# A change to a kernel

A Trainium2 kernel in raw Bass. Each change is traced through the code before it is run; then its result is given, and at the end why.

## The inputs

From the reference program:

~~~python
kernel_name = 'mk_vit_tower_d1_tok_img1024_r4_3ddd13'
~~~

The reference program's inputs, by name, type and shape:

~~~text
x: float32 [16, 3, 256, 256]
L0_tok_scharr: float32 [2, 1, 3, 3]
L0_attn_gamma: float32 [256]
L0_attn_beta: float32 [256]
L0_attn_LR: float32 [64]
L0_attn_LI: float32 [64]
L0_attn_CR: float32 [256, 64]
L0_attn_CI: float32 [256, 64]
L0_attn_D: float32 [256]
L0_ffn_w_gate: float32 [1024, 256]
L0_ffn_w_up: float32 [1024, 256]
L0_ffn_w_down: float32 [256, 1024]
~~~

## The kernel

This version passes the check below. Parts that the changes do not touch are left out, as marked.

~~~python
import math
from contextlib import ExitStack
from itertools import islice
import concourse.bass as bass
import numpy as np
from concourse import mybir
def build_vit_block(nc, x, scharr, gamma, beta, lam_re, lam_im, c_re, c_im, d_skip, w_gate, w_up, w_down, out):
    fp32, fp16, bf16, i32 = mybir.dt.float32, mybir.dt.float16, mybir.dt.bfloat16, mybir.dt.int32
    ALU, ACT, AX = mybir.AluOpType, mybir.ActivationFunctionType, mybir.AxisListType
    B, CH, L, H = x.shape
    P = 128
    S2 = L // P
    N = lam_re.shape[0]
    INNER = w_gate.shape[0]
    KC = H // P
    IC = INNER // P
    HI = INNER // 2
# ... lines 18 to 20 left out
    CLIP = 1e-5
    QMAX = 127.0
    MAGIC = 1.5 * 2.0 ** 23
# ... lines 24 to 28 left out
    UG = 4
    NU = B // 2 * S2
    NUG = NU // UG
    GS, PS = 4, 3
    CG = 16
    CR = 2
    assert H == CR * P
# ... lines 36 to 46 stand in the diff
    EXP_C = [1.0 / math.factorial(i) for i in range(9)]
    TWO_PI = 2 * math.pi
    PI_A = 6.28125
# ... lines 50 to 56 stand in the diff
        def sb(name, shape, dt):
            return ctx.enter_context(nc.sbuf_tensor(name, shape, dt))
        def sem(name):
            return ctx.enter_context(nc.semaphore(name))
        psum = ctx.enter_context(nc.psum_tensor("psum", [P, 8, 512], fp32))
        bank = [psum[:, i, :] for i in range(8)]
        h = sb("h", [P, NT, H], fp32)
        zhi = sb("zhi", [P, NT, H], fp16)
        zlo = sb("zlo", [P, NT, H], fp16)
# ... lines 66 to 75 left out
        WN = IC * H
        raw = (raw0[:, :], img[:, 0:WN], img[:, WN:2 * WN])
# ... lines 78 to 82 left out
        toe_slot = [m.bitcast(fp16).rearrange("p (j l c e) -> p j l c e", l=P, c=CR, e=2) for m in slot32]
        GPN, BN = PS * 4 * (H + 2) // 2, 6 * P
        mixed = sb("mixed", [P, GPN + BN + 3 * P], fp32)
        gparts = mixed[:, 0:GPN].bitcast(fp16).rearrange("p (u e b w) -> p u e b w", u=PS, e=2, b=2)
# ... lines 87 to 93 stand in the diff
                img[:, 2 * WN:5 * WN // 2].bitcast(bf16), img[:, 5 * WN // 2:3 * WN].bitcast(bf16))
        pT = mixed[:, 0:INNER].bitcast(bf16).rearrange("p (a o t) -> p a o t", a=2, o=IC)
# ... lines 96 to 106 stand in the diff
        wmean = sb("wmean", [P, 3], fp32)
        winv = sb("winv", [P, 3], fp32)
# ... lines 109 to 111 left out
        F = sb("F", [P, 14, 2 * FINE], fp32)
        FI = sb("FI", [P, 2 * FINE], i32)
        work = toe[:, :]
        basis, basis_sum, basis_tmp = (work[:, i * L:(i + 1) * L] for i in range(3))
# ... lines 116 to 129 stand in the diff
        mv = sb("mv", [P, 8], fp32)
        nr = sb("nr", [P, 3, 8], fp32)
# ... lines 132 to 142 left out
        s_small = sem("s_small")
# ... lines 144 to 147 left out
        s_fill = sem("s_fill")
        s_sel = sem("s_sel")
# ... lines 150 to 156 left out
        s_wtot = sem("s_wtot")
        s_tern = sem("s_tern")
        s_wT = sem("s_wT")
        s_wTs = sem("s_wTs")
# ... lines 161 to 173 left out
        s_kpair = sem("s_kpair")
# ... lines 175 to 183 left out
        s_abs = sem("s_abs")
        s_h = sem("s_h")
        s_st = sem("s_st")
        s_nr = sem("s_nr")
# ... lines 188 to 199 stand in the diff
        s_std = sem("s_std")
# ... lines 201 to 220 left out
        s_y = sem("s_y")
# ... lines 222 to 228 stand in the diff
            def __init__(self, eng, s, per_round, rnd):
                self.eng, self.s, self.per, self.rnd, self.n = eng, s, per_round, rnd, 0
# ... lines 231 to 255 left out
        def pair_at(m):
            g, j = divmod(m, UG)
            return g, j % 2, 2 * (j // 2), B * (j % 2) + UG * g + 2 * (j // 2)
        def low_gray_done(eng, u):
            if u < POOL_LOW:
# ... lines 261 to 282 stand in the diff
            weights = (w_gate, w_up, w_down)
            def load_unit(u):
                if u >= UG:
                    sp.wait_ge(s_gray, u - UG + 1)
# ... lines 287 to 291 left out
            def load_small():
# ... lines 293 to 300 stand in the diff
                sp.dma_start(d_b[:, :], d_skip.rearrange("(a n) -> a n", a=1).broadcast_to((P, H))).then_inc(s_small, 16)
            def load_weights(i):
                if i:
                    sp.wait_ge(s_gray, NU)
                dst = raw[i].rearrange("p (o n) -> p o n", n=weights[i].shape[1])
                sp.dma_start(dst, weights[i].rearrange("(o p) n -> p o n", p=P)).then_inc(s_raw[i], 16)
            def patch(g, s):
                sp.wait_ge(s_h, UG * g + 3 + s)
                row = (P - 1) * (1 - s)
                sp.dma_start(h[row:row + 1, B * s + 4 * g:B * s + 4 * g + 4, :],
                             seam_rows[s:s + 1, 4 * g:4 * g + 4, :]).then_inc(s_patch[S2 * g + s], 16)
            def load_toeplitz(i):
                if i == TS - 2:
                    sp.wait_ge(s_h, NU)
# ... lines 315 to 328 stand in the diff
            load_seam()
# ... lines 330 to 346 left out
            for i in range(TS):
                load_toeplitz(i)
                if i == 1:
                    for s in range(S2):
# ... lines 351 to 357 stand in the diff
                s, b = divmod(n, B)
                sp.dma_start(out[b, s * P:(s + 1) * P, :], h[:, n, :]).then_inc(s_store, 16)
            sp.wait_ge(s_store, 16 * NT)
# ... lines 361 to 383 stand in the diff
            def tt(dst, p, q, op):
                link(pool.tensor_tensor(dst, p, q, op=op))
# ... lines 386 to 414 left out
            def modes():
# ... lines 416 to 430 left out
                yield from exponential(mag, arg, kk, rr, tmp, FI[:, :])
# ... lines 432 to 437 stand in the diff
                tt(ei, mag, sine, ALU.mult)
                ts(xr, er[:, 1:2], -1.0, None, ALU.add)
# ... lines 440 to 470 left out
            def low_gray(u):
                pool.wait_ge(s_ghi, u + 1)
                pool.tensor_tensor(gparts[:, u % PS, 1, :, 1:H + 1], gray[:, u % GS], gparts[:, u % PS, 0, :, 1:H + 1],
                                   op=ALU.subtract).then_inc(s_glo_late, 1)
# ... lines 475 to 485 stand in the diff
            for k in range(NU + 4):
                if POOL_LOW <= k + 1 < NU:
# ... lines 488 to 494 left out
                if 0 <= g < NUG - 1 and c < 2:
                    low_parts(UG * g + 2 * c)
# ... lines 497 to 512 stand in the diff
                n = GT * r + i
# ... lines 514 to 544 left out
        def _(act):
            def red(u):
# ... lines 547 to 549 left out
                nc.scalar.activation(gray[:, u % GS], img_u[:, u % UG, :, 0, :], ACT.Copy, scale=GRAY[0] * XS).then_inc(s_red, 1)
# ... lines 551 to 557 stand in the diff
            def magnitudes(u):
# ... lines 559 to 561 left out
                nc.scalar.activation(maps[:, u % 2].rearrange("p o b w -> p o (b w)"), psum[:, 2 * (u % 2):2 * (u % 2) + 2, :],
                                     ACT.Abs, scale=1.0 / (XS * BS)).then_inc(s_abs, 1)
# ... lines 564 to 580 stand in the diff
                                     accum_out=wsum[:, i:i + 1]).then_inc(s_wsum, 1)
            def weight_back(i):
                for k in range(KC):
                    act.wait_ge(s_wT, KC * i + k + 1)
                    src = bank[2 + k].bitcast(bf16)
                    if i < 2:
                        nc.scalar.activation((wgT, wuT)[i][:, k, :], src, ACT.Copy).then_inc(s_wTs, 1)
                    else:
                        nc.scalar.activation(wdT[:, :, k * P:(k + 1) * P], src.rearrange("p (o n) -> p o n", n=P),
                                             ACT.Copy).then_inc(s_wTs, 1)
# ... lines 591 to 593 left out
            for k in range(TAIL):
# ... lines 595 to 600 left out
                if k == 3:
# ... lines 602 to 616 stand in the diff
                if c % GT == 0:
# ... lines 618 to 673 left out
        def _(pe):
            T = nc.tensor
            def edges(u):
# ... lines 677 to 681 left out
                for o in range(2):
                    dst = bank[2 * (u % 2) + o]
                    for dx in range(3):
                        for i, (bp, gp) in enumerate(((0, 0), (0, 1), (1, 0))):
# ... lines 686 to 718 stand in the diff
                    last.then_inc(s_wT, 1)
            def filter_products():
# ... lines 721 to 727 stand in the diff
                last.then_inc(s_K, 1)
            def largest_tap():
                pe.wait_ge(s_kmax, 1)
                T.transpose(bank[7][0:1, 0:P], ksc[:, 0:1], ident32[:, :]).then_inc(s_kmT, 1)
                pe.wait_ge(s_krow, 1)
                T.matmul(bank[7][:, 256:257], ones[0:1, 0:P], ksc[0:1, 1:2], start=True, stop=True).then_inc(s_kbc, 1)
            for k in range(TAIL):
                if k < NU:
                    edges(k)
                if k == 2:
# ... lines 738 to 779 stand in the diff
                if from_start(r, c, 1):
                    pe.wait_ge(s_xTs, n)
                for k in range(KC):
                    last = T.transpose(bank[4][:, 64 * k:64 * k + 64].bitcast(fp16), xq[:, c % 2, k * P:(k + 1) * P], ident16[:, :])
# ... lines 784 to 795 left out
            def p_transpose(r, c):
# ... lines 797 to 800 left out
                for o in range(IC):
                    last = T.transpose(bank[5][:, 64 * o:64 * o + 64].bitcast(fp16), pq[:, c % 2, o * P:(o + 1) * P], ident16[:, :])
                last.then_inc(s_pT, 1)
            def down(r, c):
                n = GT * r + c
                pe.wait_ge(s_pTs, n + 1)
# ... lines 807 to 813 stand in the diff
            def step(r, c, tiles_left=True):
                if from_start(r, c, LAG):
                    p_transpose(r, c - LAG)
                if from_start(r, c, 1) and (tiles_left or c == 0):
# ... lines 818 to 826 stand in the diff
                step(0, c)
            with pe.Fori(1, NT // GT) as r:
# ... lines 829 to 833 left out
        def _(dve):
            V = nc.vector
# ... lines 836 to 838 left out
            for dy in range(3):
                for o in range(2):
                    for dx in range(3):
                        m = band[:, 3 * o + dx, :]
                        tap = taps[:, 9 * o + 3 * dy + dx:9 * o + 3 * dy + dx + 1]
                        if dy == 0:
                            ins = V.tensor_scalar(m, shift[:, 0, :], tap, None, ALU.mult)
                        else:
                            ins = V.scalar_tensor_tensor(out=m, in0=shift[:, dy, :], scalar=tap, in1=m, op0=ALU.mult, op1=ALU.add)
                link(ins)
            link(V.tensor_copy(bparts[:, 0], band[:, :, :]))
# ... lines 850 to 856 stand in the diff
                for c in (1, 2):
                    link(V.scalar_tensor_tensor(out=gx, in0=sx[:, c], scalar=GRAY[c] / 2, in1=gx, op0=ALU.mult, op1=ALU.add))
# ... lines 859 to 868 left out
            def seam_sum():
                link(V.scalar_tensor_tensor(out=he[:, :, :], in0=he[:, :, :], scalar=-1.0, in1=he[:, :, :], op0=ALU.mult, op1=ALU.max))
                V.tensor_tensor(he[:, 0, :], he[:, 0, :], he[:, 1, :], op=ALU.add).then_inc(s_seam, 1)
# ... lines 872 to 883 stand in the diff
                link(V.tensor_copy(ccT[:, :], bank[7][:, 0:H]))
                V.tensor_tensor(ccTb[:, :], ccT[:, :], beta_b[:, :], op=ALU.mult).then_inc(s_ccTs, 1)
# ... lines 886 to 890 left out
            def mode_basis():
# ... lines 892 to 897 left out
                er, ei, ft = F[:, 11, :], F[:, 12, :], F[:, 13, :]
                ca, fa = over(ft[:, 0:FINE], er[:, 0:FINE])
                cb, fb = over(ft[:, FINE:], ei[:, 0:FINE])
                V.tensor_tensor(square(basis), ca, fa, op=ALU.mult)
# ... lines 902 to 913 stand in the diff
                link(ins)
                V.tensor_reduce(ksc[:, 0:1], kf[:, :, :], axis=AX.XY, op=ALU.max, apply_absolute_value=True).then_inc(s_kmax, 1)
            def filter_parts():
                dve.wait_ge(s_kmT, 1)
                link(V.tensor_reduce(ksc[0:1, 1:2], bank[7][0:1, 0:P], axis=AX.X, op=ALU.max))
                V.tensor_scalar(ksc[0:1, 1:2], ksc[0:1, 1:2], 1e-30, None, ALU.max).then_inc(s_krow, 1)
                dve.wait_ge(s_kbc, 1)
                link(V.reciprocal(ksc[:, 3:4], bank[7][:, 256:257]))
# ... lines 922 to 930 stand in the diff
                V.scalar_tensor_tensor(out=dst, in0=img_u[:, q, :, 1, :], scalar=GRAY[1] * XS, in1=dst, op0=ALU.mult, op1=ALU.add).then_inc(s_g1, 1)
                next(between, None)
                dve.wait_ge(s_g1, u + 1)
                V.scalar_tensor_tensor(out=dst, in0=img_u[:, q, :, 2, :], scalar=GRAY[2] * XS, in1=dst, op0=ALU.mult, op1=ALU.add).then_inc(s_gray, 1)
# ... lines 935 to 943 left out
            def token_scales(g):
# ... lines 945 to 950 left out
                for ins in rsqrt_steps(v, y, nri[:, :], t):
                    ch.step(ins)
                    yield
# ... lines 954 to 963 stand in the diff
                        low_part(m - 2)
                    if m >= UG:
                        dve.wait_ge(s_zlo, m - UG + 1)
                    _, s, q, t = pair_at(m)
                    for i in range(2):
                        n = 4 * s + q + i
                        ins = V.tensor_scalar(z32[:, s, q + i, :], h[:, t + i, :], mv[:, n:n + 1], nr[:, 1, n:n + 1], ALU.subtract, ALU.mult)
                    ins.then_inc(s_z, 1)
# ... lines 972 to 981 stand in the diff
                if k < POOL_LOW:
# ... lines 983 to 996 left out
                if k == 10:
# ... lines 998 to 1003 stand in the diff
                if 0 <= g < NUG:
# ... lines 1005 to 1010 left out
                    if c == 2:
# ... lines 1012 to 1031 stand in the diff
                dve.wait_ge(s_fst, GT * (r + 1))
                ch = Chain(dve, s_mom, 4, r)
# ... lines 1034 to 1072 left out
            def product(r, c, piece):
# ... lines 1074 to 1088 left out
                dve.wait_ge(s_inv, n + 1)
                V.tensor_scalar(sc, inv, QMAX, gsc[:, 2, bass.ds(n, 1)], ALU.mult, ALU.min).then_inc(s_psc, 1)
# ... lines 1091 to 1099 stand in the diff
                else:
                    for _ in piece:
# ... lines 1102 to 1118 stand in the diff
_OUTS = [((16, 256, 256), 'float32')]
# ... lines 1120 to 1130 left out
    for i, (shape, dtype) in enumerate(_OUTS):
# ... lines 1132 to 1137 left out
~~~

## The check

Each version is built for the chip and then run in the instruction-level simulator with its race detector on. The run must end, and the outputs must be finite and agree with the reference within bounds. A version can fail by a data race, a semaphore race, a deadlock, NaN or inf, wrong values, a read of memory that it has not written, or a refusal by the build. The simulator fills memory that was never written with NaN and refuses most reads of bytes that still belong to an earlier tile.

## Change 1, to the kernel above

~~~diff
--- before.py
+++ after.py
@@ -36,11 +36,13 @@
     NG = H // CG
     TS = 6
     POOL_LOW = 10
+    WS = 1024.0
+    UB = 8
+    UC = H // UB
     NT = B * S2
     GT = 8
     LAG = 4
     PIECES = (4, 4, 4, 4, 4, 5, 4, 0)
-    PRE = 4
     FINE = 16
     LN2_HI = 0.693359375
     LN2_LO = float(np.float32(math.log(2.0) - LN2_HI))
@@ -50,7 +52,7 @@
     PI_B = round((TWO_PI - PI_A) * 2 ** 20) / 2 ** 20
     PI_C = float(np.float32(TWO_PI - PI_A - PI_B))
     PI_32 = float(np.nextafter(np.float32(math.pi), np.float32(0)))
-    filters = nc.dram_tensor("filters", (H // CR, P + L, CR, 2), fp16, kind="Internal").ap()
+    filters = nc.dram_tensor("filters", (H // CR, 2 * P, CR, 2), fp16, kind="Internal").ap()
     seam_rows = nc.dram_tensor("seam_rows", (S2, B, H), fp32, kind="Internal").ap()
     ctx = ExitStack()
     with ctx:
@@ -87,7 +89,7 @@
         band = mixed[:, GPN:GPN + BN].rearrange("p (i r) -> p i r", r=P)
         shift = mixed[:, GPN + BN:GPN + BN + 3 * P].rearrange("p (i r) -> p i r", r=P)
         z32 = sb("z32", [P, 2, UG, H], fp32)
-        znat = sb("znat", [P, 2, 2, UG, H], fp16)
+        state_p = z32[:, :, :, :].rearrange("p s b w -> p (s b w)").rearrange("p (r a n) -> p r a n", r=2, a=2)
         prod = z32[:, :, :, :].rearrange("p s b w -> p (s b w)").rearrange("p (a n) -> p a n", a=2)
         pq = sb("pq", [P, 2, INNER], fp16)
         tern = (pq[:, :, :].rearrange("p a n -> p (a n)").bitcast(bf16),
@@ -96,11 +98,12 @@
         ysb = mixed[:, INNER:INNER + 2 * H].rearrange("p (a n) -> p a n", a=2)
         xq = mixed[:, INNER + 2 * H:INNER + 3 * H].bitcast(fp16).rearrange("p (a n) -> p a n", a=2)
         xT = mixed[:, INNER + 3 * H:INNER + 4 * H].bitcast(bf16).rearrange("p (a k t) -> p a k t", a=2, k=KC)
+        ybuf = mixed[:, 0:INNER].rearrange("p (a n) -> p a n", a=2)
+        ust = mixed[:, INNER:INNER + 3 * UC * B].rearrange("p (a c b) -> p a c b", a=3, b=B)
         ident32 = sb("ident32", [P, P], fp32)
         ident16 = sb("ident16", [P, P], fp16)
         identb = sb("identb", [P, P], bf16)
         ones = sb("ones", [P, L], fp32)
-        flip = sb("flip", [P, P], fp16)
         taps = sb("taps", [P, 18], fp32)
         bparts = sb("bparts", [P, 2, 6, P], fp16)
         wsum = sb("wsum", [P, 3], fp32)
@@ -116,14 +119,22 @@
         ge = work[0:2 * B, 18 * L:18 * L + 3 * (H + 2)].rearrange("p (y w) -> p y w", y=3)
         he = work[0:2 * B, 22 * L:24 * L].rearrange("p (o w) -> p o w", o=2)
         seam_x = work[0:2 * B, 8 * L:8 * L + CH * 3 * H].rearrange("p (c w) -> p c w", c=CH)
-        kf = work[:, 3 * L:(3 + CR) * L].rearrange("p (c l) -> p c l", l=L)
-        cc = sb("cc", [P, KC, 2, N], fp32)
+        kf = work[:, 3 * L:3 * L + CR * P].rearrange("p (c l) -> p c l", l=P)
+        powers = work[:, 5 * L:5 * L + P]
+        powers_tmp = work[:, 6 * L:6 * L + P]
+        cc = sb("cc", [P, KC, 4, N], fp32)
+        far_basis = sb("far_basis", [P, P], fp32)
+        fts = sb("fts", [P, 2, FINE // 2], fp32)
+        half_sign = sb("half_sign", [P, 1], fp32)
+        state_w = sb("state_w", [P, 2, 3 * N], fp16)
+        state_c = sb("state_c", [P, 2, H], fp32)
+        gamma_b = sb("gamma_b", [P, H], fp32)
         ccT = sb("ccT", [P, H], fp32)
         ccTb = sb("ccTb", [P, H], fp32)
         gd = sb("gd", [P, 3, CR], fp32)
         beta_b = sb("beta_b", [P, H], fp32)
         d_b = sb("d_b", [P, H], fp32)
-        kpair = sb("kpair", [P, P + L, CR, 2], fp16)
+        kpair = sb("kpair", [P, 2 * P, CR, 2], fp16)
         bias = sb("bias", [P, S2, H], fp32)
         ksc = sb("ksc", [P, 6], fp32)
         st = sb("st", [P, 8, 6], fp32)
@@ -188,12 +199,19 @@
         s_z = sem("s_z")
         s_zhi = sem("s_zhi")
         s_zlo = sem("s_zlo")
-        s_flip = sem("s_flip")
-        s_fhi = sem("s_fhi")
-        s_flo = sem("s_flo")
         s_hb = sem("s_hb")
         s_toe = [sem(f"s_toe{i}") for i in range(TS)]
         s_conv = sem("s_conv")
+        s_near = sem("s_near")
+        s_even = sem("s_even")
+        s_state = sem("s_state")
+        s_sprod = sem("s_sprod")
+        s_ust = sem("s_ust")
+        s_pow = sem("s_pow")
+        s_powT = sem("s_powT")
+        s_sw = sem("s_sw")
+        s_sc = sem("s_sc")
+        s_clip = sem("s_clip")
         s_cadd = sem("s_cadd")
         s_fst = sem("s_fst")
         s_mom = sem("s_mom")
@@ -222,7 +240,7 @@
         s_out = sem("s_out")
         s_store = sem("s_store")
         s_zero = sem("s_zero")
-        NSMALL = 10
+        NSMALL = 13
         TAIL = NU + 10
         block = ctx.enter_context(nc.Block())
         class Chain:
@@ -261,22 +279,10 @@
                 eng.wait_ge(s_glo, u + 1)
             else:
                 eng.wait_ge(s_glo_late, u - POOL_LOW + 1)
-        def turns_at(k):
-            g, c = divmod(k - 11, UG)
-            if g < 0 or g >= NUG or (g and c > 1):
-                return ()
-            return (c,) if g == 0 else (UG * g + 2 * c, UG * g + 2 * c + 1)
-        def turn_bank(m):
-            return 4 if m < UG else 4 + 2 * (m % 2)
-        def far_pair(c):
-            i = PRE + 2 * (c - 1)
-            return i if PRE <= i < NG else None
         def cen_slots(r, i, count):
             return cen[:, bass.ds((r % 2) * GT + i, count), :]
-        def conv_bank(g):
-            return 4 + g % 4 if g < NG + PRE else 7
-        def toeplitz_waits(eng, i):
-            eng.wait_ge(s_toe[i % TS], sum(32 if n < NG else 16 for n in range(i % TS, i + 1, TS)))
+        def state_slot(i):
+            return state_p[:, i % 2]
         @block.sync
         def _(sp):
             view = x.rearrange("(k b) c (s p) w -> k s p (b c) w", b=2, s=S2)
@@ -293,8 +299,9 @@
                 for half in (0, N):
                     sp.dma_start(sm[half:half + N, 0:1], lam_re.rearrange("(n a) -> n a", a=1)).then_inc(s_small, 16)
                     sp.dma_start(sm[half:half + N, 1:2], lam_im.rearrange("(n a) -> n a", a=1)).then_inc(s_small, 16)
-                sp.dma_start(cc[:, :, 0, :], c_re.rearrange("(k p) n -> p k n", p=P)).then_inc(s_small, 16)
-                sp.dma_start(cc[:, :, 1, :], c_im.rearrange("(k p) n -> p k n", p=P)).then_inc(s_small, 16)
+                for a, part in enumerate((c_re, c_re, c_im, c_im)):
+                    sp.dma_start(cc[:, :, a, :], part.rearrange("(k p) n -> p k n", p=P)).then_inc(s_small, 16)
+                sp.dma_start(gamma_b[:, :], gamma.rearrange("(a n) -> a n", a=1).broadcast_to((P, H))).then_inc(s_small, 16)
                 for i, vec in enumerate((gamma, d_skip)):
                     sp.dma_start(gd[:, i, :], vec.rearrange("(p c) -> p c", c=CR)).then_inc(s_small, 16)
                 sp.dma_start(beta_b[:, :], beta.rearrange("(a n) -> a n", a=1).broadcast_to((P, H))).then_inc(s_small, 16)
@@ -315,14 +322,12 @@
                 elif i == TS - 1:
                     low_gray_done(sp, NU - 1)
                 elif i >= TS:
-                    sp.wait_ge(s_conv, i - TS + 1)
-                half, g = divmod(i, NG)
+                    sp.wait_ge(s_near, i - TS + 1)
                 pairs = CG // CR
-                for p0, l0 in ((0, P // 2), (P // 2, 0)) if half == 0 else ((0, 0),):
-                    count = P // 2 if half == 0 else P
-                    first = filters[g * pairs:(g + 1) * pairs, P * half + 1 + p0 + l0:P * half + 2 + p0 + l0, 0:1, 0:1]
-                    src = bass.AP(first.tensor, first.offset, [[2 * CR, count], [2 * CR * (P + L), pairs], [1, 2 * CR * (P - l0)]])
-                    sp.dma_start(toe_slot[i % TS][p0:p0 + count, :, l0:].rearrange("p j l c e -> p j (l c e)"), src)\
+                for p0, count in ((0, P), (P // 2, P // 2)):
+                    first = filters[i * pairs:(i + 1) * pairs, p0:p0 + 1, 0:1, 0:1]
+                    src = bass.AP(first.tensor, first.offset, [[2 * CR, P // 2], [2 * CR * 2 * P, pairs], [1, 2 * CR * count]])
+                    sp.dma_start(toe_slot[i % TS][p0:p0 + P // 2, :, 0:count].rearrange("p j l c e -> p j (l c e)"), src)\
                         .then_inc(s_toe[i % TS], 16)
             sp.dma_start(taps[:, :], scharr.rearrange("o i y x -> i (o y x)").broadcast_to((P, 18))).then_inc(s_taps, 16)
             load_unit(0)
@@ -351,7 +356,7 @@
                         patch(3, s)
             for i in (1, 2):
                 load_weights(i)
-            for i in range(TS, S2 * NG):
+            for i in range(TS, NG):
                 load_toeplitz(i)
             for n in range(NT):
                 sp.wait_ge(s_out, n + 1)
@@ -361,23 +366,21 @@
         @block.gpsimd
         def _(pool):
             G = nc.gpsimd
-            for m in (shift, identb, ident32, ident16, flip):
+            for m in (shift, identb, ident32, ident16):
                 pool.memset(m[:, :, :] if m is shift else m[:, :], 0.0).then_inc(s_fill, 1)
-            pool.wait_ge(s_fill, 5)
+            pool.wait_ge(s_fill, 4)
             for dy in range(3):
                 pool.affine_select(out=shift[:, dy, :], in_=shift[:, dy, :], compare_op=ALU.not_equal, fill=BS / 2,
                                    base=1 - dy, pattern=[[-1, P]], channel_multiplier=1).then_inc(s_sel, 1)
             pool.memset(gparts[:, :, :, :, :], 0.0).then_inc(s_fill, 1)
             pool.memset(ge[:, :, :], 0.0).then_inc(s_fill, 1)
             pool.memset(ones[:, :], 1.0).then_inc(s_fill, 1)
-            pool.memset(kpair[:, 0:P], 0.0).then_inc(s_fill, 1)
+            pool.memset(kpair[:, P:], 0.0).then_inc(s_fill, 1)
             pool.iota(FI[:, 0:FINE], pattern=[[1, FINE]], base=0, channel_multiplier=0).then_inc(s_fill, 1)
             pool.iota(FI[:, FINE:], pattern=[[FINE, FINE]], base=0, channel_multiplier=0).then_inc(s_fill, 1)
             for m in (identb, ident32, ident16):
                 pool.affine_select(out=m[:, :], in_=m[:, :], compare_op=ALU.not_equal, fill=1.0, base=0,
                                    pattern=[[-1, P]], channel_multiplier=1).then_inc(s_sel, 1)
-            pool.affine_select(out=flip[:, :], in_=flip[:, :], compare_op=ALU.not_equal, fill=1.0, base=1 - P,
-                               pattern=[[1, P]], channel_multiplier=1).then_inc(s_sel, 1)
             link = Chain(pool, s_p, 0, 0).step
             def ts(dst, src, a, b, op0, op1=ALU.bypass):
                 link(pool.tensor_scalar(dst, src, a, b, op0=op0, op1=op1))
@@ -432,6 +435,7 @@
                 for lo, quarter in ((0, 0), (N, 1)):
                     link(pool.memset(sm[lo:lo + N, 10:11], 1.0 - quarter))
                     link(pool.memset(sm[lo:lo + N, 11:12], float(quarter)))
+                    link(pool.memset(half_sign[lo:lo + N, :], (2 * quarter - 1) / WS))
                 yield
                 pool.wait_ge(s_sin, 2)
                 tt(er, mag, cosine, ALU.mult)
@@ -475,11 +479,8 @@
             def low_parts(m0):
                 for m in (m0, m0 + 1):
                     pool.wait_ge(s_zhi, m + 1)
-                    if m >= UG:
-                        pool.wait_ge(s_flip, m - UG + 1)
-                    _, s, q, _ = pair_at(m)
-                    pool.tensor_tensor(znat[:, 1, s, q:q + 2, :], z32[:, s, q:q + 2, :], znat[:, 0, s, q:q + 2, :],
-                                       op=ALU.subtract).then_inc(s_zlo, 1)
+                    _, s, q, t = pair_at(m)
+                    pool.tensor_tensor(zlo[:, t:t + 2, :], z32[:, s, q:q + 2, :], zhi[:, t:t + 2, :], op=ALU.subtract).then_inc(s_zlo, 1)
             powers = modes()
             for _ in islice(powers, 3):
                 pass
@@ -497,16 +498,28 @@
             pool.wait_ge(s_kpair, 1)
             pool.wait_ge(s_h, NU)
             pool.wait_ge(s_glo_late, NU - POOL_LOW)
+            pool.wait_ge(s_zlo, UG * (NUG - 1))
             for m in slot32:
-                low = m.rearrange("p (j x) -> p j x", x=P * CR)[0:P // 2, :, 0:P // 2 * CR]
+                low = m.rearrange("p (j x) -> p j x", x=P * CR)[P // 2:, :, P // 2 * CR:]
                 pool.memset(low, 0.0).then_inc(s_zero, 1)
             pool.wait_ge(s_z, UG * NUG)
             pool.wait_ge(s_bias, 1)
-            with pool.Fori(0, NG) as r:
-                ch = bass.ds(CG * r, CG)
+            pool.wait_ge(s_zero, TS)
+            def state_sum(i):
+                pool.wait_ge(s_sprod, 2 * (i + 1))
+                if i >= 3:
+                    pool.wait_ge(s_conv, 2 * (i - 2))
+                a, b = (state_slot(i)[:, k].rearrange("p (b c) -> p c b", b=B) for k in range(2))
+                pool.tensor_tensor(ust[:, i % 3], a, b, op=ALU.add).then_inc(s_ust, 1)
+            def add_bias(g):
+                ch = slice(CG * g, CG * g + CG)
                 for s in range(S2):
                     t = slice(B * s, B * s + B)
                     pool.tensor_tensor(h[:, t, ch], h[:, t, ch], bias[:, s:s + 1, ch].broadcast_to((P, B, CG)), op=ALU.add).then_inc(s_hb, 1)
+            for g in range(NG):
+                if g % 2 == 0:
+                    state_sum(g // 2)
+                add_bias(g)
             def centre(r, i):
                 if i == 0:
                     pool.wait_ge(s_mom, 4 * (r + 1))
@@ -551,7 +564,7 @@
             def high_gray(u):
                 act.wait_ge(s_gray, u + 1)
                 if u == 0:
-                    act.wait_ge(s_fill, 6)
+                    act.wait_ge(s_fill, 5)
                 if u >= PS:
                     act.wait_ge(s_edge, u - PS + 1)
                 nc.scalar.activation(gparts[:, u % PS, 0, :, 1:H + 1], gray[:, u % GS], ACT.Copy).then_inc(s_ghi, 1)
@@ -564,17 +577,8 @@
             def high_parts(g):
                 for m in range(UG * g, UG * g + UG):
                     act.wait_ge(s_z, m + 1)
-                    if m >= UG:
-                        act.wait_ge(s_flip, m - UG + 1)
-                    _, s, q, _ = pair_at(m)
-                    nc.scalar.activation(znat[:, 0, s, q:q + 2, :], z32[:, s, q:q + 2, :], ACT.Copy).then_inc(s_zhi, 1)
-            def turned(m):
-                act.wait_ge(s_flip, m + 1)
-                t = pair_at(m)[3]
-                for part, dst, done in ((0, zhi, s_fhi), (1, zlo, s_flo)):
-                    if part == 0 or m < UG * (NUG - 1):
-                        src = bank[turn_bank(m) + part].rearrange("p (b w) -> p b w", b=2)
-                        nc.scalar.activation(dst[:, t:t + 2, :], src, ACT.Copy).then_inc(done, 1)
+                    _, s, q, t = pair_at(m)
+                    nc.scalar.activation(zhi[:, t:t + 2, :], z32[:, s, q:q + 2, :], ACT.Copy).then_inc(s_zhi, 1)
             def weight_sum(i):
                 act.wait_ge(s_raw[i], 16)
                 nc.scalar.activation(tern[i], raw[i], ACT.Abs,
@@ -602,15 +606,26 @@
                     for i in range(2):
                         act.wait_ge(s_angle, i + 1)
                         nc.scalar.activation(F[:, 9 + i, :], F[:, 7 + i, :], ACT.Sin).then_inc(s_sin, 1)
-                for m in turns_at(k - 1):
-                    turned(m)
                 g, c = divmod(k - 10, UG)
                 if 0 <= g < NUG and c == 0:
                     high_parts(g)
-            for i in range(3):
-                weight_sum(i)
-            for i in range(3):
-                weight_back(i)
+            def evict(g):
+                act.wait_ge(s_near, g + 1)
+                if g >= 2:
+                    act.wait_ge(s_conv, g - 1)
+                src = bank[4 + g % 2].rearrange("p (q l) -> p q l", l=P)[:, :, ::-1]
+                nc.scalar.activation(ybuf[:, g % 2].rearrange("p (q l) -> p q l", l=P), src, ACT.Copy).then_inc(s_even, 1)
+            def ternary_end(i):
+                act.wait_ge(s_clip, i + 1)
+                nc.scalar.activation(tern[i], raw[i], ACT.Copy, bias=-MAGIC).then_inc(s_tern, 1)
+            for g in range(NG):
+                if g in (0, 3, 7):
+                    weight_sum((0, 3, 7).index(g))
+                evict(g)
+                if g in (3, 7, 11):
+                    ternary_end(g // 4)
+                if g in (6, 10, 14):
+                    weight_back(g // 4 - 1)
             nc.scalar.activation(spare[:, :], ones[:, 0:1], ACT.Silu)
             def x_quantize(r, c):
                 n = GT * r + c
@@ -686,33 +701,24 @@
                             last = T.matmul(dst, bparts[:, bp, 3 * o + dx, :], gparts[:, u % PS, gp, :, dx:dx + H],
                                             start=(dx + i == 0), stop=(dx + i == 4))
                 last.then_inc(s_edge, 1)
-            def turn_round(m):
-                pe.wait_ge(s_zlo, m + 1)
-                if m == 0:
-                    pe.wait_ge(s_sel, 7)
-                if m == UG + 1:
-                    pe.wait_ge(s_kpair, 1)
-                before = m if m <= UG else m - 1
-                if before:
-                    pe.wait_ge(s_fhi, before)
-                    pe.wait_ge(s_flo, before)
-                _, s, q, _ = pair_at(m)
-                T.matmul(bank[turn_bank(m)], flip[:, :], znat[:, 0, s, q:q + 2, :], start=True, stop=True)
-                T.matmul(bank[turn_bank(m) + 1], flip[:, :], znat[:, 1, s, q:q + 2, :], start=True, stop=True).then_inc(s_flip, 1)
             def modes_transposed():
                 pe.wait_ge(s_small, 16 * NSMALL)
-                pe.wait_ge(s_sel, 7)
-                for k in range(KC):
-                    last = T.transpose(bank[7][:, k * P:(k + 1) * P], cc[:, k].rearrange("p a n -> p (a n)"), ident32[:, :])
+                pe.wait_ge(s_sel, 6)
+                for a, dst in ((1, bank[7][:, 0:H]), (0, bank[5][:, 0:H]), (2, bank[5][:, H:])):
+                    for k in range(KC):
+                        last = T.transpose(dst[:, k * P:(k + 1) * P], cc[:, k, a:a + 2].rearrange("p a n -> p (a n)"), ident32[:, :])
                 last.then_inc(s_ccT, 1)
+            def powers_transposed():
+                pe.wait_ge(s_pow, 1)
+                T.transpose(bank[4][:, 0:P], powers, ident32[:, :]).then_inc(s_powT, 1)
             def weight_total(i):
                 pe.wait_ge(s_wsum, i + 1)
-                T.matmul(bank[i % 2][:, 0:1], ones[:, 0:P], wsum[:, i:i + 1], start=True, stop=True).then_inc(s_wtot, 1)
+                if i:
+                    pe.wait_ge(s_wTs, KC * i)
+                T.matmul(bank[3][:, 0:1], ones[:, 0:P], wsum[:, i:i + 1], start=True, stop=True).then_inc(s_wtot, 1)
             def weight_transposed(i):
                 pe.wait_ge(s_tern, i + 1)
                 for k in range(KC):
-                    if KC * i + k >= 2:
-                        pe.wait_ge(s_wTs, KC * i + k - 1)
                     for o in range(IC):
                         at = o * H + k * P if i < 2 else k * INNER + o * P
                         last = T.transpose(bank[2 + k][:, 64 * o:64 * o + 64].bitcast(bf16), tern[i][:, at:at + P], identb[:, :])
@@ -721,7 +727,7 @@
                 pe.wait_ge(s_basis, 1)
                 pe.wait_ge(s_ccTs, 1)
                 for c in range(CR):
-                    T.matmul(bank[7][:, c * L:(c + 1) * L], ccT[:, :].rearrange("n (j c) -> n j c", c=CR)[:, :, c], basis,
+                    T.matmul(bank[7][:, c * P:(c + 1) * P], ccT[:, :].rearrange("n (j c) -> n j c", c=CR)[:, :, c], basis[:, 0:P],
                              start=True, stop=True)
                 for s in range(S2):
                     last = T.matmul(bank[6][:, s * H:(s + 1) * H], basis_sum[:, s * P:(s + 1) * P], ccTb[:, :], start=True, stop=True)
@@ -738,42 +744,63 @@
                     modes_transposed()
                 if k == 10:
                     filter_products()
+                    powers_transposed()
                 if k == 13:
                     largest_tap()
-                for m in turns_at(k):
-                    turn_round(m)
-            def convolve(i, t_count, dst, free):
-                toeplitz_waits(pe, i)
-                g, blocks = i % NG, toe_slot[i % TS]
-                if free is not None:
-                    pe.wait_ge(s_cadd, free)
-                if i < TS:
-                    pe.wait_ge(s_zero, i + 1)
-                for c in range(CG):
-                    lhs = blocks[:, c // CR, :, c % CR]
-                    o = dst[:, c * t_count:(c + 1) * t_count]
-                    zh, zl = zhi[:, 0:t_count, g * CG + c], zlo[:, 0:t_count, g * CG + c]
-                    T.matmul(o, lhs[:, :, 0], zh, start=True, stop=False)
-                    T.matmul(o, lhs[:, :, 0], zl, start=False, stop=False)
-                    last = T.matmul(o, lhs[:, :, 1], zh, start=False, stop=True)
+            def state(i):
+                if i == 0:
+                    pe.wait_ge(s_sw, 1)
+                    pe.wait_ge(s_abs, NU)
+                else:
+                    pe.wait_ge(s_sprod, 2 * i)
+                ch = slice(UC * i, UC * i + UC)
+                for k in range(2):
+                    hi, lo = (state_w[:, e, N * k:N * k + 2 * N] for e in range(2))
+                    T.matmul(bank[k], hi, zhi[:, 0:B, ch], start=True, stop=False)
+                    T.matmul(bank[k], hi, zlo[:, 0:B, ch], start=False, stop=False)
+                    T.matmul(bank[k], lo, zhi[:, 0:B, ch], start=False, stop=True).then_inc(s_state, 1)
+            def near(g):
+                pe.wait_ge(s_toe[g % TS], 32 * (g // TS + 1))
+                if g < TS:
+                    pe.wait_ge(s_zero, g + 1)
+                if g >= 2:
+                    pe.wait_ge(s_even, g - 1)
+                else:
+                    pe.wait_ge((s_sw, s_sc)[g], 1)
+                blocks = toe_slot[g % TS]
+                for q in range(CG // 4):
+                    for k, (z, e) in enumerate(((zhi, 0), (zlo, 0), (zhi, 1))):
+                        for j in range(4):
+                            c = 4 * q + j
+                            last = T.matmul(psum[32 * j:32 * j + NT, 4 + g % 2, P * q:P * q + P], z[:, 0:NT, g * CG + c],
+                                            blocks[:, c // CR, :, c % CR, e], start=(k == 0), stop=(k == 2))
+                last.then_inc(s_near, 1)
+            def natural(g):
+                if g >= 2:
+                    pe.wait_ge(s_cadd, g - 1)
+                pe.wait_ge(s_ust, g // 2 + 1)
+                dst = bank[6 + g % 2].rearrange("p (c t) -> p c t", t=NT)
+                T.matmul(dst[:, :, B:], far_basis[:, :], ust[:, g // 2 % 3, CG * (g % 2):CG * (g % 2) + CG, :],
+                         start=True, stop=False, skip_group_check=True)
+                pe.wait_ge(s_even, g + 1)
+                for q in range(CG // 4):
+                    last = T.matmul(bank[6 + g % 2][:, P * q:P * q + P], ybuf[:, g % 2, P * q:P * q + P], ident32[:, :],
+                                    is_transpose=True, start=False, stop=True, skip_group_check=True)
                 last.then_inc(s_conv, 1)
-            def convolve_far(i):
-                g = NG + i
-                if i < PRE:
-                    convolve(g, B, bank[conv_bank(g)], g - 3)
-                else:
-                    half = i % 2 * CG * B
-                    convolve(g, B, bank[conv_bank(g)][:, half:half + CG * B], g if i % 2 == 0 else None)
-            pe.wait_ge(s_fhi, UG * NUG)
-            pe.wait_ge(s_flo, UG * NUG)
+            pe.wait_ge(s_zhi, UG * NUG)
+            pe.wait_ge(s_zlo, UG * NUG)
+            state(0)
             for g in range(NG):
-                convolve(g, NT, bank[conv_bank(g)], g - 3 if g >= 4 else None)
+                near(g)
+                if g:
+                    natural(g - 1)
+                if g % 2 == 0 and g + 2 < NG:
+                    state(g // 2 + 1)
                 if g in (1, 5, 9):
                     weight_total(g // 4)
-                if g in (5, 9, 13):
+                if g in (4, 8, 12):
                     weight_transposed(g // 4 - 1)
-            for i in range(2):
-                convolve_far(i)
+            natural(NG - 1)
             def x_transpose(r, c):
                 n = GT * r + c
                 pe.wait_ge(s_xq, n + 1)
@@ -807,7 +834,7 @@
                 if from_start(r, c, 1):
                     pe.wait_ge(s_ysb, n)
                 else:
-                    pe.wait_ge(s_cadd, NG + PRE - 1)
+                    pe.wait_ge(s_cadd, NG)
                 for o in range(IC):
                     last = T.matmul(bank[6][:, 0:H], pT[:, c % 2, o, :], wdT[:, o, :], start=(o == 0), stop=(o == IC - 1))
                 last.then_inc(s_y, 1)
@@ -818,9 +845,6 @@
                     gate_up(r, c - 1)
                 if tiles_left:
                     x_transpose(r, c)
-                if isinstance(r, int) and r == 0:
-                    for i in range(2, PRE) if c == 0 else range(far_pair(c), far_pair(c) + 2) if far_pair(c) else ():
-                        convolve_far(i)
                 if from_start(r, c, LAG):
                     down(r, c - LAG)
             for c in range(GT):
@@ -850,7 +874,7 @@
             V.tensor_tensor(bparts[:, 1], band[:, :, :], bparts[:, 0], op=ALU.subtract).then_inc(s_band, 1)
             def seam_gray():
                 dve.wait_ge(s_seamx, 32)
-                dve.wait_ge(s_fill, 11)
+                dve.wait_ge(s_fill, 10)
                 gx = ge[:, :, 1:H + 1]
                 sx = seam_x.rearrange("p c (y w) -> p c y w", w=H)
                 link(V.tensor_scalar(gx, sx[:, 0], GRAY[0] / 2, None, ALU.mult))
@@ -872,12 +896,11 @@
             def ternary(i):
                 dve.wait_ge(s_wtot, i + 1)
                 c = slice(i, i + 1)
-                link(V.tensor_scalar(wmean[:, c], bank[i % 2][:, 0:1], 1.0 / (INNER * H), CLIP, ALU.mult, ALU.max))
+                link(V.tensor_scalar(wmean[:, c], bank[3][:, 0:1], 1.0 / (INNER * H), CLIP, ALU.mult, ALU.max))
                 link(V.reciprocal(winv[:, c], wmean[:, c]))
                 link(V.tensor_scalar(wq[:, c], wmean[:, c], 1.0 / QMAX, None, ALU.mult))
                 link(V.tensor_scalar(raw[i], raw[i], winv[:, c], -1.0, ALU.mult, ALU.max))
-                link(V.tensor_scalar(raw[i], raw[i], 1.0, MAGIC, ALU.min, ALU.add))
-                V.tensor_scalar(tern[i], raw[i], MAGIC, None, ALU.subtract).then_inc(s_tern, 1)
+                V.tensor_scalar(raw[i], raw[i], 1.0, MAGIC, ALU.min, ALU.add).then_inc(s_clip, 1)
             def mode_matrices():
                 dve.wait_ge(s_ccT, 1)
                 dve.wait_ge(s_small, 16 * NSMALL)
@@ -902,12 +925,35 @@
                 link(V.tensor_tensor(square(basis_tmp), cb, fb, op=ALU.mult))
                 link(V.tensor_tensor(basis, basis, basis_tmp, op=ALU.subtract))
                 V.tensor_tensor_scan(basis_sum, ones[:, :], basis, 0.0, ALU.mult, ALU.add).then_inc(s_basis, 1)
+                V.tensor_copy(far_basis[:, :], basis[:, 1:P + 1])
+                cr, ci = er[:, FINE:FINE + FINE // 2], ei[:, FINE:FINE + FINE // 2]
+                V.tensor_copy(fts[0:N, 0, :], cr[0:N, ::-1])
+                V.tensor_copy(fts[0:N, 1, :], ci[0:N, ::-1])
+                V.tensor_copy(fts[N:, 0, :], ci[N:, ::-1])
+                link(V.tensor_scalar(fts[N:, 1, :], cr[N:, ::-1], -1.0, None, ALU.mult))
+                shape = (P, FINE // 2, FINE)
+                def outer(dst, a, f):
+                    return V.tensor_tensor(dst.rearrange("p (c f) -> p c f", f=FINE),
+                                           a.rearrange("p (c o) -> p c o", o=1).broadcast_to(shape),
+                                           f[:, FINE - 1::-1].rearrange("p (o f) -> p o f", o=1).broadcast_to(shape), op=ALU.mult)
+                outer(powers, fts[:, 0, :], er[:, 0:FINE])
+                link(outer(powers_tmp, fts[:, 1, :], ei[:, 0:FINE]))
+                V.tensor_tensor(powers, powers, powers_tmp, op=ALU.subtract).then_inc(s_pow, 1)
+            def state_weights():
+                dve.wait_ge(s_powT, 1)
+                for lo, n, to in ((0, 2 * N, 0), (0, N, 2 * N)):
+                    ins = V.tensor_scalar(state_w[:, 0, to:to + n], bank[4][:, lo:lo + n], WS, None, ALU.mult)
+                link(ins)
+                for lo, n, to in ((0, 2 * N, 0), (0, N, 2 * N)):
+                    ins = V.scalar_tensor_tensor(out=state_w[:, 1, to:to + n], in0=bank[4][:, lo:lo + n], scalar=WS,
+                                                 in1=state_w[:, 0, to:to + n], op0=ALU.mult, op1=ALU.subtract)
+                ins.then_inc(s_sw, 1)
             def filter_taps():
                 dve.wait_ge(s_K, 1)
                 V.tensor_tensor(bias[:, :, :], bank[6].rearrange("p (s w) -> p s w", s=S2),
                                 d_b[:, :].rearrange("p (a w) -> p a w", a=1).broadcast_to((P, S2, H)), op=ALU.add).then_inc(s_bias, 1)
                 for c in range(CR):
-                    ins = V.tensor_scalar(kf[:, c, :], bank[7][:, c * L:(c + 1) * L], gd[:, 0, c:c + 1], None, ALU.mult)
+                    ins = V.tensor_scalar(kf[:, c, :], bank[7][:, c * P:(c + 1) * P], gd[:, 0, c:c + 1], None, ALU.mult)
                 link(ins)
                 for c in range(CR):
                     ins = V.tensor_tensor(kf[:, c, 0:1], kf[:, c, 0:1], gd[:, 2, c:c + 1], op=ALU.add)
@@ -922,9 +968,14 @@
                 link(V.tensor_scalar(ksc[:, 3:4], ksc[:, 3:4], KS, None, ALU.mult))
                 link(V.tensor_scalar(ksc[:, 4:5], bank[7][:, 256:257], 1.0 / (KS * ZS), None, ALU.mult))
                 link(V.tensor_scalar(kf[:, :, :], kf[:, :, :], ksc[:, 3:4], None, ALU.mult))
-                by_channel = kpair[:, P:].rearrange("p l c e -> p c l e")
-                link(V.tensor_copy(by_channel[:, :, :, 0], kf[:, :, :]))
-                V.tensor_tensor(by_channel[:, :, :, 1], kf[:, :, :], by_channel[:, :, :, 0], op=ALU.subtract).then_inc(s_kpair, 1)
+                by_channel = kpair[:, 0:P].rearrange("p l c e -> p c l e")
+                link(V.tensor_copy(by_channel[:, :, :, 0], kf[:, :, ::-1]))
+                V.tensor_tensor(by_channel[:, :, :, 1], kf[:, :, ::-1], by_channel[:, :, :, 0], op=ALU.subtract).then_inc(s_kpair, 1)
+                V.tensor_scalar(ksc[:, 0:1], ksc[:, 3:4], 1.0 / WS, None, ALU.mult)
+                link(V.tensor_scalar(ksc[:, 5:6], ksc[:, 3:4], half_sign[:, :], None, ALU.mult))
+                V.scalar_tensor_tensor(out=state_c[:, 0, :], in0=bank[5][:, 0:H], scalar=ksc[:, 0:1], in1=gamma_b[:, :], op0=ALU.mult, op1=ALU.mult)
+                V.scalar_tensor_tensor(out=state_c[:, 1, :], in0=bank[5][:, H:], scalar=ksc[:, 5:6], in1=gamma_b[:, :],
+                                       op0=ALU.mult, op1=ALU.mult).then_inc(s_sc, 1)
             def to_gray(u, between):
                 dve.wait_ge(s_red, u + 1)
                 dst, q = gray[:, u % GS], u % UG
@@ -954,10 +1005,8 @@
                 ch.end()
             def low_part(m):
                 dve.wait_ge(s_zhi, m + 1)
-                dve.wait_ge(s_flip, m - UG + 1)
-                _, s, q, _ = pair_at(m)
-                V.tensor_tensor(znat[:, 1, s, q:q + 2, :], z32[:, s, q:q + 2, :], znat[:, 0, s, q:q + 2, :],
-                                op=ALU.subtract).then_inc(s_zlo, 1)
+                _, s, q, t = pair_at(m)
+                V.tensor_tensor(zlo[:, t:t + 2, :], z32[:, s, q:q + 2, :], zhi[:, t:t + 2, :], op=ALU.subtract).then_inc(s_zlo, 1)
             def tokens(g):
                 for m in range(UG * g, UG * g + UG):
                     if g == NUG - 1 and m % UG >= 2:
@@ -972,10 +1021,6 @@
                 if g == NUG - 1:
                     low_part(UG * NUG - 2)
                     low_part(UG * NUG - 1)
-            def low_turned(m):
-                dve.wait_ge(s_flip, m + 1)
-                t = pair_at(m)[3]
-                V.tensor_copy(zlo[:, t:t + 2, :], bank[turn_bank(m) + 1].rearrange("p (b w) -> p b w", b=2)).then_inc(s_flo, 1)
             scales = iter(())
             to_gray(0, scales)
             for k in range(TAIL):
@@ -998,6 +1043,7 @@
                     mode_basis()
                 if k == 12:
                     filter_taps()
+                    state_weights()
                 if k == 14:
                     filter_parts()
                 g, c = divmod(k - 7, UG)
@@ -1012,20 +1058,30 @@
                         for _ in scales:
                             pass
                         tokens(g)
-            for m in range(UG * (NUG - 1), UG * NUG):
-                low_turned(m)
-            def add_conv(g, t0, tiles, count, bank_no, groups=1):
-                dve.wait_ge(s_conv, count + groups)
-                dst = h[:, t0:t0 + tiles, g * CG:(g + groups) * CG]
-                V.scalar_tensor_tensor(out=dst, in0=bank[bank_no][:, 0:groups * CG * tiles].rearrange("p (c t) -> p t c", t=tiles),
-                                       scalar=ksc[:, 4:5], in1=dst, op0=ALU.mult, op1=ALU.add).then_inc(s_cadd, groups)
-            def add_far(i):
-                add_conv(i, B, B, NG + i, conv_bank(NG + i), 1 if i < PRE else 2)
+            def add_conv(g):
+                dve.wait_ge(s_hb, S2 * (g + 1))
+                dve.wait_ge(s_conv, g + 1)
+                dst = h[:, :, g * CG:(g + 1) * CG]
+                V.scalar_tensor_tensor(out=dst, in0=bank[6 + g % 2].rearrange("p (c t) -> p t c", t=NT), scalar=ksc[:, 4:5], in1=dst,
+                                       op0=ALU.mult, op1=ALU.add).then_inc(s_cadd, 1)
+            def state_products(i):
+                if i >= 2:
+                    dve.wait_ge(s_ust, i - 1)
+                if i == 0:
+                    dve.wait_ge(s_zlo, UG * NUG)
+                    dve.wait_ge(s_zhi, UG * NUG)
+                for k in range(2):
+                    dve.wait_ge(s_state, 2 * i + k + 1)
+                    weight = state_c[:, k:k + 1, UC * i:UC * i + UC].broadcast_to((P, B, UC))
+                    V.tensor_tensor(state_slot(i)[:, k].rearrange("p (b c) -> p b c", b=B), bank[k].rearrange("p (b c) -> p b c", b=B),
+                                    weight, op=ALU.mult).then_inc(s_sprod, 1)
+            state_products(0)
             for g in range(NG):
+                if g % 2 == 0 and g + 2 < NG:
+                    state_products(g // 2 + 1)
                 if g in (2, 6, 10):
                     ternary(g // 4)
-                dve.wait_ge(s_hb, S2 * (g + 1))
-                add_conv(g, 0, NT, g, conv_bank(g))
+                add_conv(g)
             def stats(r, i):
                 V.bn_stats(fst[:, i, :], h[:, GT * r + i, :]).then_inc(s_fst, 1)
             def moments(r):
@@ -1091,9 +1147,6 @@
                 for _ in piece:
                     pass
             def step(r, c, norms):
-                if r == 0:
-                    for i in range(1, PRE) if c == 0 else (far_pair(c - 1),) if far_pair(c - 1) else ():
-                        add_far(i)
                 piece = islice(norms, PIECES[c])
                 if from_start(r, c, 1):
                     product(r, c - 1, piece)
@@ -1102,17 +1155,12 @@
                         pass
             dve.wait_ge(s_cadd, NG)
             norms = prepare(0)
-            for _ in range(GT + 4):
-                next(norms)
-            add_far(0)
             for _ in norms:
                 pass
             for r in range(NT // GT):
                 norms = prepare(r + 1) if r < NT // GT - 1 else iter(())
                 for c in range(GT):
                     step(r, c, norms)
-                if r == 0:
-                    dve.wait_ge(s_cadd, 2 * NG)
             product(NT // GT, -1, iter(()))
 _INS = ['x', 'L0_tok_scharr', 'L0_attn_gamma', 'L0_attn_beta', 'L0_attn_LR', 'L0_attn_LI', 'L0_attn_CR', 'L0_attn_CI',
         'L0_attn_D', 'L0_ffn_w_gate', 'L0_ffn_w_up', 'L0_ffn_w_down']
~~~

### Trace

1. Hunks in order.
- Constants: WS, UB=8, UC added; PRE removed. `filters` becomes 2P rows.
- Buffers: znat and flip go. `state_p` is over z32; `ybuf` and `ust` are over `mixed`. kf is narrower; `powers` and `powers_tmp` sit in `work`. cc has 4 parts; far_basis, fts, half_sign, state_w, state_c and gamma_b are new; kpair is 2P wide.
- Semaphores: s_flip, s_fhi and s_flo go. s_near, s_even, s_state, s_sprod, s_ust, s_pow, s_powT, s_sw, s_sc and s_clip come. NSMALL is 13.
- Helpers: the turn and far-bank helpers go.
- SP: small loads and Toeplitz loads change; 16 slots are loaded in all.
- Pool: fill and select counts, low_parts, zero block, state_sum and add_bias.
- ACT: high_parts, evict, ternary_end, and weight_sum/weight_back inside the g loop.
- PE: transposes into banks 7, 5, 4; weight_total in bank 3; state in banks 0/1; near in banks 4/5; natural in banks 6/7.
- DVE: ternary reads bank 3; powers, state_weights, kpair reversed, state_c, add_conv and state_products.

2. Sizes. The output shape gives B=16, L=H=256; then P=128, S2=2, NT=32, NG=16, KC=2, UC=32. ybuf half must hold 512 columns, so INNER=1024. `mixed` holds 1548+768+384=2700 words; ust ends at 1024+3*512=2560. z32 has 2048 words, exactly 2*2*512 for state_p. Both views fit.

3. Counts. Pool fills: 4, then gparts 5, ge 6, ones 7, kpair 8, FI 9 and 10; `s_fill, 5` and `s_fill, 10` match. Selects: 3+3=6, matching `s_sel, 6`. Small loads: 4+4+1+2+1+1=13, equal to NSMALL.

4. Is z32 overwritten too early by state products? DVE waits `s_zlo, UG * NUG` and `s_zhi, UG * NUG` before the first write, and all readers of z32 signal one of these. A slot's reuse at i>=2 waits `s_ust, i - 1`. Ordered.

5. Banks. state(0) writes banks 0/1 after `s_abs, NU`, so magnitudes has read them. state(1) waits s_sprod>=2. near(0) writes bank 4 after s_sw, incremented by the last DVE read of the powers. near(1) writes bank 5 after s_sc, incremented by the last DVE read of bank 5. natural(0) (bank 6) follows near(1) on PE, and DVE's bias read from bank 6 precedes s_sc on the in-order DVE queue. Bank 7's reads in filter_parts also precede s_sc.

6. ybuf and ust over gparts: evict(0) waits s_near>=1, behind every edge product, since MATMULs complete in program order. Pool's ust write follows `s_h, NU` and `s_glo_late`. evict(2) waits `s_conv, 1`, so natural(0) has read ybuf slot 0. ust slot reuse at i=3 waits s_conv>=2, covering natural(0) and natural(1), its two readers.

7. Do the early trips run? PE g=0: near(0), state(1) (s_sprod>=2 from state_products(0)). PE g=1: near(1), natural(0) needs s_ust>=1 from Pool, then weight_total(0), where `if i:` is false; it needs s_wsum>=1, from ACT's g=0. DVE g=2 runs ternary(0) and raises s_clip to 1. ACT g=3 runs weight_sum(1), evict(3), ternary_end(0), so s_tern=1. PE g=4: near(4) needs s_even>=3, natural(3) needs s_cadd>=2; weight_transposed(0) needs s_tern>=1. All can be met, with s_wT reaching 2.

8. Bank 3 is shared by weight_total and the k=1 transposes. The new guard is `if i: pe.wait_ge(s_wTs, KC * i)`. It orders the write behind weight_back(i-1), but when does ACT reach that? PE calls `weight_total(g // 4)` at `g in (1, 5, 9)`: at g=5, i=1, the wait is s_wTs>=2. s_wTs is raised only in weight_back. ACT calls it at `g in (6, 10, 14)`, and the first call, weight_back(6//4-1=0), follows `evict(g)` for g=6.

9. evict(6) begins with `act.wait_ge(s_near, g + 1)`, that is s_near>=7. The increment to 7 comes from near(6), issued in PE's g=6 trip. In trip g=5 PE issues near(5) (s_near=6), natural(4), no state as g is odd, then weight_total(1). Its s_wTs wait stands ahead of near(6) in the PE stream.

10. Can another path raise s_wTs? The TAIL loops precede this and no printed line of them calls weight_back; the omitted ACT lines 591 to 593 cannot be read, but the old weight_back calls, now removed from after the TAIL loop, were the full set of three. The later calls are at g=10 and 14. So s_wTs stays 0. The cycle is PE weight_total(1) -> weight_back(0) -> evict(6) -> near(6) -> PE weight_total(1). No timing avoids it.

11. Could SP or Pool be a blocker earlier? load_toeplitz(6) waits `s_near, 1`, met. Weight loads 1 and 2 come before it and wait on `s_gray, NU`, met in the tail. near(5) uses slot 5 at s_toe>=32, from two DMAs. None stops before g=5.

12. Other new operands. state: lhsT is [128,128] fp16, moving 16x32=512 columns, one bank. near: outputs at partitions 32j with 32 columns of z, legal column tiles; groups in separate quadrants, each q finished before the next start. state_w slices 0:128 and 64:192 lie within 192. natural writes the 16 far tiles with start=True, then fp32 transposes with start=False over all columns. The Trainium skill's PSUM page says only 1- or 2-byte transposes never accumulate; an fp32 one is not excluded, so this is a doubt about values only, and it matters only if the run ends.

13. powers: linked after fts, with s_pow on the last; PE waits s_pow before reading. powers lies at 5L, clear of kf (3L to 4L) and basis (0 to 3L). state_weights waits s_powT before s_kpair can rise, so a filter load over these bytes cannot come before the read. far_basis reads basis after a link. These close.

14. Weighing: the accumulating transpose in natural is a possible value fault. The wait of weight_total(1) on s_wTs is certain on every schedule and stops PE at g=5, ACT at evict(6), then DVE, Pool and SP behind them. No earlier race was found in the printed lines. The forecast is a deadlock.

Verdict before the run: it deadlocks (chance of passing: 3 in 100).

### Result

The version failed with a semaphore race.

~~~text
SemaphoreRace: DVE (I-4058) increments semaphore 159:s_zlo from 12 to 13 and is not ordered after Pool (I-552)'s wait for it >= 12, which can be met by Pool (I-545) (incremented it to 11), Pool (I-547) (incremented it to 12) and also by Pool (I-545) (incremented it to 11) and this update: on hardware the wait may pass after either.
~~~

## Trying a fix

The message: DVE's first `low_part`, m=12, raises s_zlo from 12 to 13, unordered against Pool's wait for 12. NU is 16, so `pool.wait_ge(s_zlo, UG * (NUG - 1))` means Pool's twelve low parts. DVE runs `low_part(m - 2)` at m=14, having waited only for s_zlo>=10 at m=13, so its update can replace Pool's twelfth. DVE's own wait for 11 before rewriting z32 has the same hole. The change removed the s_flip wait that ordered these increments and added Pool's wait. The repair here orders DVE's increments after Pool's twelve; a wait for m inside `low_part` serves both waits. Separately, steps 8 to 10 of the trace find a cycle through `weight_total(1)`, which this report precedes. `weight_back` can follow evict(5), evict(9) and evict(13) instead; the near products of the first two precede the waiting totals.

~~~diff
--- before.py
+++ after.py
@@ -625,5 +625,5 @@
                 if g in (3, 7, 11):
                     ternary_end(g // 4)
-                if g in (6, 10, 14):
+                if g in (5, 9, 13):
                     weight_back(g // 4 - 1)
             nc.scalar.activation(spare[:, :], ones[:, 0:1], ACT.Silu)
@@ -1006,4 +1006,5 @@
             def low_part(m):
                 dve.wait_ge(s_zhi, m + 1)
+                dve.wait_ge(s_zlo, m)
                 _, s, q, t = pair_at(m)
                 V.tensor_tensor(zlo[:, t:t + 2, :], z32[:, s, q:q + 2, :], zhi[:, t:t + 2, :], op=ALU.subtract).then_inc(s_zlo, 1)
~~~

The wait for 12 orders DVE's increment to 13 after all of Pool's, and DVE already needed 12 at m=15, so no new dependency cycle is seen. The weight copies need s_wT of 2, 4 and 6, raised in PE trips 4, 8 and 12, before ACT trips 5, 9 and 13 need them; totals 1 and 2 then get s_wTs. The accumulating fp32 transpose in `natural` and races hidden until now remain the risks. Chance of passing: 70 in 100.

The patched version passed the check.

The run confirms that the two hunks together pass; neither was tested alone, and the patched version was not run on a chip. The patch cures the race: DVE's increments now follow Pool's twelve, and so do its writes of z32 for pairs 14 and 15. The wait for 12 moves from m=15 to m=14. A separate semaphore for `low_part` would also do, if each wait for all 16 were split into one wait on each semaphore. The weight copies keep their place inside the g loop, one trip earlier. Only the moves from 6 to 5 and from 10 to 9 break a cycle: no weight total waits for the third copy, so the move from 14 to 13 was not needed for that.

## Why change 1 failed

The deciding rule comes from the settled semantics of a wait for at least a count: an increment that it did not count, and that could stand in for one it counted, must be ordered after the wait or after the increments that it counted. DVE's first one was ordered after neither.

The passing kernel had the same shared counter. There ACT ran `turned(11)`, with `act.wait_ge(s_flip, m + 1)`, before `high_parts(3)`; PE's `turn_round(11)` had waited s_zlo>=12, so s_zhi>=13 implied 12. The change removed that chain.

A chip can be harmed: DVE's wait for 11 could pass on Pool's 10 plus its own increment, and `tokens` would overwrite the z32 of pair 10 while Pool reads it (not run). Whether Pool's early pass alone harms data is not settled; the slot32 layout is not printed.

The trace in hindsight. No step visited the added `pool.wait_ge(s_zlo, UG * (NUG - 1))`. Step 4 rested on "all readers of z32 signal one of these" for the total of 16, which holds, since a wait for 16 counts every increment; it did not ask which engines raise s_zlo or what orders them at 11 and 12. The lines that answer this were printed. Step 14's "No earlier race was found" rested on that. Removing `turned` and the s_flip waits was never followed as lost ordering.

Steps 8 to 10 hold on recount. That deadlock was never shown by a run, because the race came first; the patched version breaks the cycle by moving `weight_back` and passes. Step 12's doubt about the accumulating fp32 transpose in `natural` did not fail the check: the patched version keeps those lines.

To carry over. When a change removes waits and hand-offs between engines, list every semaphore raised from more than one engine or by more than one DMA and check each partial-count wait: every increment that it does not count, and that could stand in for one it counts, must be ordered behind the wait, or behind the increments it counts, by a chain that still exists.
